# A change to a kernel

A Trainium2 kernel in raw Bass. Each change is traced through the code before it is run; then its result is given, and at the end why.

## The inputs

From the reference program:

~~~python
kernel_name = 'mk_decoder_postln_d1_seqx_r8_e1b203'
~~~

The reference program's inputs, by name, type and shape:

~~~text
x: float32 [1, 1024, 128]
ctx_1024: float32 [1, 6404, 128]
mask_SxS2_ik0: int32 [1024, 6404]
L0_attn_Wq: float32 [128, 128]
L0_attn_bq: float32 [128]
L0_attn_Wk: float32 [128, 8]
L0_attn_bk: float32 [8]
L0_attn_Wv: float32 [128, 8]
L0_attn_bv: float32 [8]
L0_attn_Wo: float32 [128, 128]
L0_attn_bo: float32 [128]
L0_xattn_Wq: float32 [128, 128]
L0_xattn_bq: float32 [128]
L0_xattn_Wk: float32 [128, 128]
L0_xattn_bk: float32 [128]
L0_xattn_Wv: float32 [128, 128]
L0_xattn_bv: float32 [128]
L0_xattn_Wo: float32 [128, 128]
L0_xattn_bo: float32 [128]
L0_ffn_router_w: float32 [8, 128]
L0_ffn_router_b: float32 [8]
L0_ffn_expert_w: float32 [8, 128, 128]
L0_ffn_expert_b: float32 [8, 128]
~~~

## The kernel

This version passes the check below. Parts that the changes do not touch are left out, as marked.

~~~python
from contextlib import ExitStack
import concourse.bass as bass
from concourse import mybir
F32 = mybir.dt.float32
F32R = mybir.dt.float32r
BF16 = mybir.dt.bfloat16
I32 = mybir.dt.int32
U32 = mybir.dt.uint32
U8 = mybir.dt.uint8
ALU = mybir.AluOpType
ACT = mybir.ActivationFunctionType
AX = mybir.AxisListType
ds = bass.ds
P = 128
D = 128
Q = 1024
QT = Q // P
# ... lines 18 to 20 left out
KEYS = 6404
KS, KC = 1024, 256
SBLK, CBLK = KS // P, KC // P
NBLK = SBLK + CBLK
NP = -(-(KEYS - KS) // KC)
KPAD = KS + NP * KC
FRONT = KPAD - KEYS
NB = KPAD // P
KUSE = KS + KC
CHUNKS = KPAD // KC
HALFT = KPAD // 2
PROD = 4 * DH
# ... lines 33 to 37 left out
UNITS = 16
SELF_U = 8
RU = 10
SRU = 8
# ... lines 42 to 47 left out
LOWEST = -3.0e38
# ... lines 49 to 84 left out
RT_AT, ST_AT = ring(rt_order, 2), ring(st_order, 3)
FREED = {"rt": ("rt_free", 0), "mrow": ("mrow_free", 1), "mk": ("mk_done", 1),
         "st": ("st_free", 0), "mcol": ("mexp", 1), "mv": ("mv_done", 1)}
# ... lines 88 to 98 left out
def decoder_layer(nc, t, out):
    ctx = ExitStack()
    with ctx:
# ... lines 102 to 109 left out
        x = sb("x", [P, QT, D])
# ... lines 111 to 141 left out
        Vs = sb("Vs", [P, QT, VW])
# ... lines 143 to 145 left out
        mxs = sb("mxs", [P, 2, 2, QT])
        mxc = sb("mxc", [P, 2, 2 + NP, QT])
        finx = sb("finx", [P, QT])
# ... lines 149 to 157 left out
        down = sb("down", [P, NP])
        steer = sb("steer", [1, 2], I32)
        sc1 = sb("sc1", [P, 8])
        stat = sb("stat", [P, QT, 6])
        mv = sb("mv", [P, QT, 2])
        rstd, shift = sb("rstd", [P, QT]), sb("shift", [P, 4])
        lg = sb("lg", [P, 6, QT, E])
        rsm = sb("rsm", [P, 4, QT])
# ... lines 166 to 170 left out
        maskI = [big[:, k * HALFT:(k + 1) * HALFT] for k in range(2)]
        dead8 = big[:, m0:m0 + HALFT // 4].bitcast(U8)
        acc8 = big[:, m0 + HALFT // 4:m0 + 3 * HALFT // 4].bitcast(U8)
        acc = big[:, m0 + 3 * HALFT // 4:m0 + 3 * HALFT // 4 + KPAD // 2].bitcast(BF16)
        kx_hi = big[:, 0:KUSE].bitcast(F32R)
        kx_lo = big[:, KUSE:2 * KUSE].bitcast(F32)
        s0_ = 2 * KUSE
        cdead, cpart, penr = (big[:, s0_ + k * KC:s0_ + (k + 1) * KC].bitcast(F32) for k in range(3))
        fx = big[:, s0_ + 3 * KC:s0_ + 3 * KC + 2 * P].bitcast(F32)
        s1_ = s0_ + 3 * KC + 2 * P
        we = big[:, s1_:s1_ + E * D].bitcast(F32).rearrange("p (e o) -> p e o", e=E)
        s2_ = s1_ + E * D
        G_W = 2 * KUSE
        gint = big[:, s2_:s2_ + G_W].rearrange("p (t k) -> p t k", k=KUSE)
        grow = big[:, s2_ + G_W:s2_ + 2 * G_W].bitcast(BF16).rearrange("p (t k) -> p t k", k=KUSE)
        gcol = big[:, s2_ + 2 * G_W:s2_ + 3 * G_W].bitcast(BF16).rearrange("p (t k) -> p t k", k=KUSE)
        def experts_room(first):
            room = big[:, first:first + 7 * HALF].bitcast(F32)
            return (room[:, 0:4 * HALF].rearrange("p (t e) -> p t e", e=4 * D),
                    room[:, 4 * HALF:6 * HALF].rearrange("p (t e) -> p t e", e=2 * D),
                    room[:, 6 * HALF:7 * HALF].rearrange("p (t e) -> p t e", e=D))
        e_prod, e_two, e_sum = zip(experts_room(0), experts_room(s2_))
        vroom = Vx[:, :, :, :].rearrange("p b h w -> p (b h w)")
        qfull, qlow, qhigh = vroom[:, 0:Q], vroom[:, Q:2 * Q], vroom[:, 2 * Q:3 * Q].bitcast(F32R)
        q0z = [vroom[:, (6 + h) * HALF:(7 + h) * HALF] for h in range(DIRECT)]
        q0hi = [vroom[:, (8 + h) * HALF:(9 + h) * HALF].bitcast(F32R) for h in range(DIRECT)]
        kz, khi = vroom[:, 5 * Q:6 * Q], vroom[:, 6 * Q:7 * Q].bitcast(F32R)
        coefT = prob[0:E, 1, :]
        be_rows = [prob[:, 3 + h, 0:HALF].rearrange("p (t d) -> p t d", d=D) for h in range(2)]
        outs = prob[:, 2, :].rearrange("p (t d) -> p t d", d=D)
        qd = {a: dram(f"qd_{a}", [2, DH, HEADS, Q]) for a in "sx"}
        kd, pd = dram("kd", [HEADS, PROD, KPAD]), dram("pd", [1, KUSE])
        od = {a: dram(f"od_{a}", [UNITS, 4, 32, 256]) for a in "sx"}
        RT = [ps(f"RT{n}", [P, Q]) for n in range(2)]
        ST = [ps(f"ST{n}", [P, 512]) for n in range(3)]
        O = ps("O", [P, 512])
        sems = {n_: sem(n_) for n_ in (
            "in_xT in_w0 in_r in_w in_bo pool_step cst q_clean pen_rows bias_ready bias_moved parts_known "
            "w0_ready warm sel_made k_hi s_k_ready s_k_hi s_k_z s_k_stack s_v_ready vs_made "
# ... lines 210 to 216 stand in the diff
            "we_in shifted router_exp coef coefT bias_copied bias_in f_sum f_var f_std out0_done out_done stored").split()}
        def S(name):
            return sems[name]
        block = ctx.enter_context(nc.Block())
        def half_rows(repeated, f):
            first = (DH - PRODUCTS[f]) % DH
            return repeated.rearrange("p r d -> p (r d)")[:, first:first + 64]
        def q_part(a, f, b, j0, j1):
            r, ph = PRODUCTS[f] + 2 * b * DH, j0 // 8
            return (Qs[r:r + 2 * DH, j0:j1, :].bitcast(F32),
                    qd[a].rearrange("p d (u f) q -> (p d) u f q", f=2)
                    [:, j0 - 8 * ph:j1 - 8 * ph, f, ph * HALF:(ph + 1) * HALF])
        def tokens(ph):
            return slice(ph * HALF, (ph + 1) * HALF)
        def tiles(ph):
            return slice(4 * ph, 4 * ph + 4)
        def at(eng, value):
            return value if isinstance(value, int) else eng.snap(value)
        def wait_count(eng, semaphore, value):
            eng.wait_ge(semaphore, value)
            eng.sem_inc(S("passed"), 1)
        def chainer(eng, name):
            n_ = [0]
            def chain(ins):
                n_[0] += 1
                ins.then_inc(S(name), 1)
                eng.wait_ge(S(name), n_[0])
            return chain
        def chunk_at(eng, i):
            return eng.snap(nc.s_assert_within(eng.snap((NP - 1 - i) * KC), 0, KPAD - KS - KC))
        @block.sync
        def _(sp):
            def load(dst, src, name):
                sp.dma_start(dst, src).then_inc(S(name), 16)
            def row(name):
                return t[name].rearrange("(o f) -> o f", o=1)
            def column(name):
                return t[name].rearrange("(p o) -> p o", o=1)
            for h in range(2):
# ... lines 256 to 267 left out
            def max_rows(G):
                sp.wait_ge(S("mx_copied"), G + 1)
# ... lines 270 to 274 left out
            def o_back(a, ph, units):
# ... lines 276 to 278 left out
                if k > 1:
                    before = ("s0", "s1", "x0")[k - 2]
                    sp.wait_ge(S("rt_free"), number(RT_AT, before + " spread"))
# ... lines 282 to 297 left out
            def gather_x_queries(ph, parts=range(4)):
                if 0 not in parts:
                    for k in parts:
                        load(*q_part("x", k // 2, k % 2, 8 * ph, 8 * ph + 8), "xq_in")
                    return
                sp.wait_ge(S("pv"), 64 * (ph + 1))
# ... lines 304 to 307 left out
                for k in parts:
                    load(*q_part("x", k // 2, k % 2, 8 * ph, 8 * ph + 8), "xq_in")
            def more_keys():
                sp.wait_ge(S("steered"), 1)
                n1 = sp.snap(sp.value_load(steer[0:1, 0:1], min_val=1, max_val=NP))
# ... lines 313 to 328 left out
            for h in range(UNITS):
# ... lines 330 to 344 left out
                if h == 2:
                    load(down[:, :], row("countdown").to_broadcast([P, NP]), "in_w")
# ... lines 347 to 357 left out
                if h in (6, 7, 8):
                    if h == 6:
                        sp.wait_ge(S("rt_free"), number(RT_AT, "k"))
# ... lines 361 to 409 left out
            sp.wait_ge(S("stored"), 16 * QT)
        @block.gpsimd
        def _(pool):
# ... lines 413 to 426 left out
            g_.memset(mhalf[:, :], -0.5).then_inc(S("cst"), 1)
            g_.memset(wcol[:, 0:31], 0.0).then_inc(S("cst"), 1)
            g_.memset(wcol[:, 31:32], 1.0).then_inc(S("cst"), 1)
            g_.memset(wcol[:, 32:63], 0.0).then_inc(S("cst"), 1)
            g_.memset(Qs[:, DIRECT:8, :].bitcast(F32), 0.0).then_inc(S("q_clean"), 1)
            steps = [3]
            def step(ins):
                steps[0] += 1
                ins.then_inc(S("pool_step"), 1)
                pool.wait_ge(S("pool_step"), steps[0])
            def load_mask(m):
                q, w = m // 2, m % 2
                if m >= 2:
                    h = (m - 2) * 3 // 4
                    pool.wait_ge(S("mask_used"), m - 1)
                    if h:
                        pool.wait_ge(S(f"max_in{h % 2}"), 16 * (h // 2 + 1))
                    else:
                        pool.wait_ge(S("q_in"), 16 * 4)
                pool.dma_start(maskI[m % 2], t["mask"][q * P:(q + 1) * P, w * HALFT:(w + 1) * HALFT]) \
                    .then_inc(S(f"mask_in{m % 2}"), 16)
            def stack(o, hi, z, sign, name):
                step(g_.tensor_scalar(hi, hi.bitcast(F32), sign, None, ALU.mult))
                g_.tensor_tensor(o, hi.bitcast(F32), z, ALU.add).then_inc(S(name), 1)
            def normalise(a, ph):
                k, w = NORMS[a, ph], tiles(ph)
                pool.wait_ge(S("var"), 4 * k)
                step(g_.tensor_scalar(rstd[:, w], mv[:, w, 1], EPS, None, ALU.add))
                g_.tensor_tensor(rstd[:, w], rstd[:, w], mhalf[:, :], ALU.pow).then_inc(S("std"), 1)
                pool.wait_ge(S("std"), k)
                for q in range(4 * ph, 4 * ph + 4):
                    g_.tensor_scalar(x[:, q, :], x[:, q, :], mv[:, q, 0:1], rstd[:, q:q + 1],
                                     ALU.subtract, ALU.mult).then_inc(S("xn"), 1)
            def split_max(G):
                pool.wait_ge(S("mx"), G + 1)
                if G:
                    pool.wait_ge(S("mx_turned"), G)
                parts = finx[:, :].rearrange("p (f t) -> p f t", f=2)
                g_.tensor_copy(mxh[:, :, 0, :], parts).then_inc(S("mx_part"), 1)
# ... lines 466 to 471 stand in the diff
                    pool.wait_ge(S("xq_out"), 32 * ph)
                g_.tensor_tensor(xq_low[:, :], xq_full[:, :], xq_high[:, :].bitcast(F32), ALU.subtract) \
                    .then_inc(S("xq_low"), 1)
            def add_bias(rows, w):
                o = x[:, w, :]
                g_.tensor_tensor(o, o, rows.unsqueeze(1).to_broadcast([P, w.stop - w.start, D]), ALU.add) \
                    .then_inc(S("x_bias"), 1)
            def next_bias(ph):
                pool.wait_ge(S("st_ready"), number(ST_AT, f"s{ph} turn"))
                add_bias(bo_sum[:, :], tiles(ph))
            pool.wait_ge(S("s_k_ready"), 1)
            for m in range(2):
                load_mask(m)
            pool.wait_ge(S("s_k_z"), 2)
            pool.wait_ge(S("s_k_hi"), 2)
            pool.wait_ge(S("s_k_stack"), 1)
            stack(Kself[:, HALF:Q], khi[:, HALF:Q], kz[:, HALF:Q], rowk[:, 6:7], "s_k_stack")
            pool.wait_ge(S("q0_hi"), 2)
            pool.wait_ge(S("q0_z"), 2)
            pool.wait_ge(S("q0_stack"), 1)
            stack(Qs[:, 1, :], q0hi[1], q0z[1], rowk[:, 7:8], "q0_stack")
            for h in range(2):
                pool.wait_ge(S("q_full"), h + 1)
                pool.wait_ge(S("q_high"), h + 1)
                g_.tensor_tensor(qlow[:, tokens(h)], qfull[:, tokens(h)], qhigh[:, tokens(h)].bitcast(F32), ALU.subtract) \
                    .then_inc(S("q_low"), 1)
            for m in range(2 * QT):
                q, w = m // 2, m % 2
                if m in MAX_AHEAD:
                    split_max(MAX_AHEAD[m])
                sums = acc8[:, w * HALFT:(w + 1) * HALFT]
                pool.wait_ge(S(f"mask_in{m % 2}"), 16 * (m // 2 + 1))
                if m >= 3:
                    pool.wait_ge(S("mask_added"), m)
                g_.tensor_scalar(sums if q == 0 else dead8, maskI[m % 2].bitcast(U32), 1.0, 0.0, ALU.min, ALU.max) \
                    .then_inc(S("mask_used"), 1)
                if m in MAX_BETWEEN:
                    split_max(MAX_BETWEEN[m])
                if q:
                    pool.wait_ge(S("mask_used"), m + 1)
                    g_.tensor_tensor(sums.bitcast(I32), sums.bitcast(I32), dead8.bitcast(I32), ALU.add) \
                        .then_inc(S("mask_added"), 1)
                else:
                    pool.sem_inc(S("mask_added"), 1)
                if m in MAX_BEHIND:
                    split_max(MAX_BEHIND[m])
                if m + 2 < 2 * QT:
                    load_mask(m + 2)
                if m in (3, 4):
                    pool.wait_ge(S("parts_known"), 1)
                    g_.tensor_copy((Kr, Kc)[m - 3][:, :], rowk[:, 2:3].to_broadcast([P, KUSE])).then_inc(S("k_clean"), 1)
                if m == 5:
                    for f in range(2):
                        g_.tensor_copy(sel[:, :, f, :, :], ident[0:64, 0:64].rearrange("p (u f j) -> p j f u", f=2, j=4)
                                       [:, :, f, :].unsqueeze(3).to_broadcast([64, 4, 8, DH])).then_inc(S("sel_made"), 1)
                if m == 6:
                    pool.wait_ge(S("in_bo"), 48)
                    add_bias(bo["s"][:, :], slice(0, QT))
                if m == 7:
                    pool.wait_ge(S("in_w"), 16 * 15)
                    g_.tensor_copy(bv_wide[:, :], bv_x[:, :].to_broadcast([P, P])).then_inc(S("bias_tile"), 1)
                if m == 13:
                    pool.wait_ge(S("q_out"), 64)
                    pool.wait_ge(S("kd_out"), 64)
# ... lines 536 to 542 stand in the diff
            split_max(12)
            low_x_queries(0)
            pool.wait_ge(S("st_free"), number(ST_AT, "bias"))
            step(g_.tensor_tensor(bo_sum[:, :], bo_sum[:, :], bo["x"][:, :], ALU.add))
            next_bias(0)
            split_max(13)
            pool.wait_ge(S("steered"), 1)
            g_.tensor_scalar(penr, cdead, sc1[:, 0:1], None, ALU.mult).then_inc(S("pen_made"), 1)
            n1 = pool.snap(pool.value_load(steer[0:1, 0:1], min_val=1, max_val=NP))
            n = pool.snap(n1 + 1)
            slow = pool.snap(pool.value_load(steer[0:1, 1:2], min_val=0, max_val=1))
            def norm_work(j):
                if j == 1:
                    normalise("s", 1)
                if j == 2:
                    low_x_queries(1)
                    next_bias(1)
                if j == 9:
                    normalise("x", 0)
            def head_rows(U, f):
                return kd[2 * (U % 8) + f]
            def usual():
                def load_rows(U, part):
                    w = (slice(0, 512), slice(512, KS), slice(KS, KUSE))[part]
                    if U and part < 2:
                        pool.wait_ge(S("rt_ready"), number(RT_AT, ("row", SELF + RU * (U - 1) + (3, 7)[part])))
                    elif U:
                        pool.wait_ge(S("mrow_ready"), number(RT_AT, ("row", SELF + RU * (U - 1) + 9)))
                    for f in range(2):
                        r = PRODUCTS[f]
                        pool.dma_start(Kr[r:r + PROD, w].bitcast(F32), head_rows(U, f)[:, w]).then_inc(S(f"kr{part}"), 16)
                def load_cols(j, half):
                    w = slice(half * KUSE // 2, (half + 1) * KUSE // 2)
                    if j and half == 0:
                        pool.wait_ge(S("st_ready"), number(ST_AT, (X(j - 1, 4), 1)))
                    elif j:
                        pool.wait_ge(S("mcol"), number(ST_AT, (X(j - 1, 9), 1)))
                    for f in range(2):
                        r = PRODUCTS[f]
                        pool.dma_start(Kc[r:r + PROD, w].bitcast(F32), head_rows(j, f)[:, w]).then_inc(S(f"kc{half}"), 16)
                def stage_v(j, half):
                    w, h = slice(5 * half, 5 * half + 5), 2 * (j % 8)
                    if j and half == 0:
                        pool.wait_ge(S("pv"), PV[X(j - 1, 4)])
                    elif j:
                        pool.wait_ge(S("mpv"), CBLK * (j + 1))
                    g_.tensor_copy(vst[:, w, :, :], Vx[:, w, h:h + 2, :]).then_inc(S(f"vs{half}"), 1)
                pool.dma_start(ctxm[:, :], t["ctxT"][:, (NP - 1) * KC:NP * KC]).then_inc(S("mctx"), 16)
                load_rows(0, 0)
                load_rows(0, 1)
                split_max(14)
                load_cols(0, 0)
                stage_v(0, 0)
                split_max(15)
                pool.wait_ge(S("kd_more"), 65)
                load_rows(0, 2)
                load_cols(0, 1)
                pool.wait_ge(S("mv_done"), 2)
# ... lines 601 to 606 stand in the diff
                    if j:
                        load_cols(j, 1)
                        stage_v(j, 1)
                    if j + 2 < UNITS:
# ... lines 611 to 618 stand in the diff
                        load_rows(j + 3, 0)
            def any_keys():
                def places(i):
                    return slice(0, KS) if i is None else ds(pool.snap(i * KC + KS), KC)
                def fetch(dst, view, ph, i, count):
                    w, keys = (slice(0, KS), slice(KPAD - KS, KPAD)) if i is None else \
                        (slice(KS, KUSE), ds(chunk_at(pool, i), KC))
                    for h in range(2):
                        pool.dma_start(gint[:, :, w], t["mask"].rearrange("(t p) k -> p t k", p=P)
                                       [:, 4 * ph + 2 * h:4 * ph + 2 * h + 2, keys]).then_inc(S(view + "_in"), 16)
                        wait_count(pool, S(view + "_in"), at(pool, count * 32 + (16 * h + 16)))
                        g_.tensor_scalar(dst[:, 2 * h:2 * h + 2, w], gint[:, :, w], 0.0, None, ALU.is_equal) \
                            .then_inc(S(view + "_ready"), 1)
                        wait_count(pool, S(view + "_ready"), at(pool, count * 2 + (h + 1)))
                def rows_of(U, i, count):
                    if not isinstance(count, int):
                        wait_count(pool, S("rows_done"), count)
                    w = slice(0, KS) if i is None else slice(KS, KUSE)
                    for f in range(2):
                        r = PRODUCTS[f]
                        pool.dma_start(Kr[r:r + PROD, w].bitcast(F32), head_rows(U, f)[:, places(i)]) \
                            .then_inc(S("kr0"), 16)
                    fetch(grow, "grow", U // 8, i, count)
                def cols_of(j, i, count):
                    if not isinstance(count, int):
                        wait_count(pool, S("cols_done"), count)
                    w = slice(0, KS) if i is None else slice(KS, KUSE)
                    for f in range(2):
                        r = PRODUCTS[f]
                        pool.dma_start(Kc[r:r + PROD, w].bitcast(F32), head_rows(j, f)[:, places(i)]) \
                            .then_inc(S("kc0"), 16)
                    h = 2 * (j % 8)
                    if i is None:
                        g_.tensor_copy(vst[:, 0:SBLK, :, :], Vx[:, 0:SBLK, h:h + 2, :]).then_inc(S("vs0"), 1)
                    else:
                        g_.tensor_copy(vst[:, SBLK:NBLK, :, :], Vx[:, ds(pool.snap(i * CBLK + SBLK), CBLK), h:h + 2, :]) \
                            .then_inc(S("vs0"), 1)
                    fetch(gcol, "gcol", j // 8, i, count)
                split_max(14)
                with pool.Fori(0, n1) as i:
                    wait_count(pool, S("mkv"), pool.snap(i + 1))
                    pool.dma_start(ctxm[:, :], t["ctxT"][:, ds(chunk_at(pool, i), KC)]).then_inc(S("mctx"), 16)
                wait_count(pool, S("kd_more"), pool.snap(n1 * 64 + 1))
                wait_count(pool, S("mv_done"), n)
                rows_of(0, None, 0)
                split_max(15)
                cols_of(0, None, 0)
                for U in range(UNITS + 1):
                    j = U - 1
                    if U < UNITS:
                        with pool.Fori(0, n1) as i:
                            rows_of(U, i, pool.snap(n * U + i + 1))
                        if U + 1 < UNITS:
                            rows_of(U + 1, None, pool.snap(n * (U + 1)))
# ... lines 673 to 678 stand in the diff
                            cols_of(j, i, pool.snap(n * j + i + 1))
                        if j + 1 < UNITS:
                            cols_of(j + 1, None, pool.snap(n * (j + 1)))
            pool.wait_ge(S("st_free"), number(ST_AT, "v1"))
            before = steps[0]
            with pool.If(slow == 0):
# ... lines 685 to 690 stand in the diff
            def upper_experts(ph, q0, q1):
                pool.wait_ge(S("st_free"), number(ST_AT, f"u{4 * ph + q1 - 1}"))
                w = slice(q0, q1)
                add(e_two[ph][:, w, :], e_prod[ph][:, w, 0:2 * D], e_prod[ph][:, w, 2 * D:4 * D])
                add(e_sum[ph][:, w, :], e_two[ph][:, w, 0:D], e_two[ph][:, w, D:2 * D])
            pool.wait_ge(S("o_copied"), 2 * UNITS)
            for q in range(2, 4):
                pool.dma_start(aTr[P - DH - 64 * (1 - q // 2):P - 64 * (1 - q // 2), (q % 2) * 256:(q % 2 + 1) * 256],
                               osb[32 * q:32 * q + DH, 1, :]).then_inc(S("o_last"), 16)
            upper_experts(0, 0, 2)
            pool.wait_ge(S("st_free"), number(ST_AT, "b0"))
            pool.wait_ge(S("f_sum"), 4 * 4)
            add(x[:, 0:4, :], x[:, 0:4, :], be_rows[0])
            upper_experts(0, 2, 4)
            pool.wait_ge(S("xn"), 16)
            g_.tensor_tensor(x[:, 0:4, :], x[:, 0:4, :], e_sum[0][:, :, :], ALU.add).then_inc(S("bias_in"), 1)
            pool.wait_ge(S("f_var"), 4)
            step(g_.tensor_scalar(rstd[:, 0:4], mv[:, 0:4, 1], EPS, None, ALU.add))
            step(g_.tensor_tensor(rstd[:, 0:4], rstd[:, 0:4], mhalf[:, :], ALU.pow))
            for q in range(4):
                g_.tensor_scalar(outs[:, q, :], x[:, q, :], mv[:, q, 0:1], rstd[:, q:q + 1], ALU.subtract, ALU.mult) \
                    .then_inc(S("out0_done"), 1)
            upper_experts(1, 0, 1)
            upper_experts(1, 1, 2)
            pool.sem_inc(S("bias_in"), 1)
            upper_experts(1, 2, 3)
            pool.sem_inc(S("bias_in"), 1)
        @block.vector
        def _(dve):
            v = nc.vector
            marked = [0]
            def mark(ins):
                marked[0] += 1
                ins.then_inc(S("dve_chain"), 1)
            def settle():
                dve.wait_ge(S("dve_chain"), marked[0])
            def ch(ins):
                mark(ins)
                settle()
# ... lines 730 to 742 left out
            for f in range(2):
                r = PRODUCTS[f]
                parts = ident[:, r:r + PROD].rearrange("p (a w d) -> p a w d", a=2, w=2)
                mark(v.tensor_reduce(rowc[:, f, 0:1], ident[:, r:r + 2 * DH], AX.X, ALU.add))
                mark(v.tensor_reduce(rowc[:, f, 1:2], ident[:, r + 2 * DH:r + PROD], AX.X, ALU.add))
                mark(v.tensor_tensor(rowc[:, f, 2:3], ident[:, 66 * f:66 * f + 1], ident[:, 66 * f + 33:66 * f + 34],
                                     ALU.add))
                mark(v.tensor_reduce(rowc[:, f, 3:4], parts[:, :, 0, :], AX.XY, ALU.add))
                mark(v.tensor_reduce(rowc[:, f, 4:5], parts[:, :, 1, :], AX.XY, ALU.add))
                mark(v.tensor_copy(rowc[:, f, 5:6], ident[:, PENROWS[f]:PENROWS[f] + 1]))
            settle()
            ch(v.tensor_tensor(rowk[:, 0:6], rowc[:, 0, :], rowc[:, 1, :], ALU.add))
            dve.sem_inc(S("parts_known"), 1)
            mark(v.tensor_tensor(rowk[:, 6:7], rowk[:, 0:1], rowk[:, 1:2], ALU.subtract))
            mark(v.tensor_tensor(rowk[:, 7:8], rowk[:, 3:4], rowk[:, 4:5], ALU.subtract))
            mark(v.tensor_scalar(rowk[:, 8:9], rowk[:, 4:5], SCALE, None, ALU.mult))
            settle()
            dve.wait_ge(S("bias_ready"), 1)
            ch(v.tensor_copy(krep[:, :], O[:, 0:1]))
            mark(v.tensor_scalar(kcon[:, :], krep[:, :], rowk[:, 1:2], rowk[:, 2:3], ALU.mult, ALU.add))
            ch(v.tensor_scalar(qrep[:, :], O[:, 1:1 + DIRECT], SCALE, None, ALU.mult))
            mark(v.tensor_scalar(qcon[:, :], qrep[:, :], rowk[:, 4:5], rowk[:, 5:6], ALU.mult, ALU.add))
            settle()
            dve.sem_inc(S("bias_moved"), 1)
            dve.wait_ge(S("s_k_ready"), 1)
            v.tensor_scalar(kz[:, 0:HALF], ST[1][:, :], rowk[:, 1:2], kcon[:, 0:1], ALU.mult, ALU.add) \
                .then_inc(S("s_k_z"), 1)
            dve.wait_ge(S("q0_hi"), 1)
            dve.wait_ge(S("q0_z"), 1)
            v.scalar_tensor_tensor(out=Qs[:, 0, :], in0=q0hi[0].bitcast(F32), scalar=rowk[:, 7:8], in1=q0z[0],
                                   op0=ALU.mult, op1=ALU.add).then_inc(S("q0_stack"), 1)
            dve.wait_ge(S("s_k_z"), 1)
            dve.wait_ge(S("s_k_hi"), 1)
            v.scalar_tensor_tensor(out=Kself[:, 0:HALF], in0=khi[:, 0:HALF].bitcast(F32), scalar=rowk[:, 6:7],
                                   in1=kz[:, 0:HALF], op0=ALU.mult, op1=ALU.add).then_inc(S("s_k_stack"), 1)
            dve.wait_ge(S("in_r"), 48)
            v.tensor_scalar(bq["s"][:, :], bq["s"][:, :], SCALE, None, ALU.mult).then_inc(S("bias_moved"), 1)
            def ready(key):
                dve.wait_ge(S("rt_ready"), number(RT_AT, key))
# ... lines 782 to 791 stand in the diff
                bank = ready(("row", r))
                freed(v.tensor_reduce(mxs[:, h % 2, c2, :].rearrange("p (f t) -> p f t", f=2)[:, :, q],
                                      bank[:, :].rearrange("p (f k) -> p f k", f=2), AX.X, ALU.max))
                if r == SELF_U:
                    dve.wait_ge(S("s_v_ready"), 1)
                    settle()
                    v.tensor_tensor(Vs[:, :, 0:DH], ST[2][:, 0:QT * DH].rearrange("p (b d) -> p b d", d=DH),
                                    bv_s[:, :].unsqueeze(1).to_broadcast([P, QT, DH]), ALU.add) \
# ... lines 800 to 813 stand in the diff
                    dve.wait_ge(S("mx_init"), 1)
                if u < SRU:
                    freed(max_of(ready(("row", r)), mxc[:, U % 2, u // 4, :], u))
                    return
                if u > SRU:
                    return
                done = dve.snap(n1 * (2 * U))
                with dve.Fori(0, n1) as i:
                    for k in range(2):
                        wait_count(dve, S("mrow_ready"), dve.snap(done + i * 2 + (k + 1)))
                        max_of(RT[RT_AT["row", r + k][2]], mxc[:, U % 2, ds(dve.snap(i + 2), 1), :]
# ... lines 825 to 831 stand in the diff
                dve.wait_ge(S("k_hi"), 1)
                freed(v.scalar_tensor_tensor(out=kz, in0=src, scalar=bk_x[:, 0:1], in1=khi.bitcast(F32),
                                             op0=ALU.add, op1=ALU.subtract))
            def more_keys():
                w = slice(KS, KUSE)
                src = RT[RT_AT["km"][2]][:, 0:KC]
                with dve.Fori(0, n1) as i:
                    wait_count(dve, S("mk_ready"), dve.snap(i + 1))
                    wait_count(dve, S("kd_more"), dve.snap(i * 64 + 1))
                    v.tensor_scalar(kx_hi[:, w], src, bk_x[:, 0:1], None, ALU.add).then_inc(S("mk_hi"), 1)
                    wait_count(dve, S("mk_hi"), dve.snap(i + 1))
                    v.scalar_tensor_tensor(out=kx_lo[:, w], in0=src, scalar=bk_x[:, 0:1], in1=kx_hi[:, w].bitcast(F32),
                                           op0=ALU.add, op1=ALU.subtract).then_inc(S("mk_done"), 1)
            def count_flags():
                M = ready("count")
                mark(v.tensor_scalar(cdead, M[:, 0:KC], 0.0, None, ALU.is_equal))
                mark(v.tensor_reduce(fl[:, 0:1], M[:, 0:KC], AX.X, ALU.max))
                dve.wait_ge(S("dve_chain"), marked[0] - 1)
                freed(v.scalar_tensor_tensor(out=cpart, in0=M[:, 0:KC], scalar=float(Q), in1=cdead,
                                             op0=ALU.is_equal, op1=ALU.add))
                dve.wait_ge(S("rt_free"), number(RT_AT, "count"))
                ch(v.tensor_reduce(fl[:, 1:2], cpart, AX.X, ALU.min))
                ch(v.tensor_scalar(fl[:, 1:2], fl[:, 1:2], -1.0, 1.0, ALU.mult, ALU.add))
                for k in range(2):
                    v.tensor_scalar(fx[:, k * P:(k + 1) * P], ident[:, :], fl[:, k:k + 1], None, ALU.mult) \
                        .then_inc(S("flags"), 1)
            def steering():
                M = ready("flags")
                live = M[:, 0:P].rearrange("p (g k) -> p k g", g=4)[:, 0:7, :]
                mark(v.tensor_reduce(sc1[:, 0:1], M[:, 0:P], AX.X, ALU.max))
                mark(v.scalar_tensor_tensor(out=sm[:, :].rearrange("p (k g) -> p k g", g=4), in0=live, scalar=0.0,
                                            in1=downx[:, :].rearrange("p (k g) -> p k g", g=4), op0=ALU.is_gt, op1=ALU.mult))
                freed(v.tensor_reduce(sc1[:, 1:2], M[:, P:2 * P], AX.X, ALU.max))
                settle()
                mark(v.tensor_reduce(sc1[:, 2:3], sm[:, :], AX.X, ALU.max))
                ch(v.tensor_scalar(sc1[:, 3:4], sc1[:, 0:1], 0.0, None, ALU.is_equal))
                dve.wait_ge(S("rt_free"), number(RT_AT, "flags"))
                ch(v.scalar_tensor_tensor(out=sc1[:, 4:5], in0=sc1[:, 1:2], scalar=0.0, in1=sc1[:, 3:4],
                                          op0=ALU.is_gt, op1=ALU.max))
                ch(v.scalar_tensor_tensor(out=sc1[:, 5:6], in0=sc1[:, 4:5], scalar=float(NP), in1=sc1[:, 2:3],
# ... lines 872 to 877 left out
                dve.sem_inc(S("steered"), 1)
# ... lines 879 to 892 left out
            def residual(a, ph):
# ... lines 894 to 897 left out
                dve.wait_ge(S("rt_free"), number(RT_AT, f"{a}{ph} y"))
# ... lines 899 to 905 left out
            def router_max(ph):
# ... lines 907 to 909 left out
                dve.wait_ge(S("rt_free"), number(RT_AT, f"x{ph} logits"))
                ch(v.tensor_reduce(rsm[:, 0, w], lg[:, 0, w], AX.X, ALU.max))
                v.tensor_tensor(lg[:, 1, w], lg[:, 0, w], bc(rsm[:, 0, w]), ALU.subtract).then_inc(S("shifted"), 1)
                ch(v.tensor_tensor(lg[:, 3, w], lg[:, 0, w], bc(rsm[:, 0, w]), ALU.is_equal))
                ch(v.tensor_tensor(lg[:, 3, w], lg[:, 3, w], down[:, NP - E:NP].unsqueeze(1).to_broadcast([P, 4, E]),
                                   ALU.mult))
                ch(v.tensor_reduce(rsm[:, 1, w], lg[:, 3, w], AX.X, ALU.max))
                ch(v.tensor_tensor(lg[:, 4, w], lg[:, 3, w], bc(rsm[:, 1, w]), ALU.is_equal))
            def router_weights(ph):
                w = tiles(ph)
                dve.wait_ge(S("router_exp"), ph + 1)
                ch(v.tensor_reduce(rsm[:, 2, w], lg[:, 2, w], AX.X, ALU.add))
# ... lines 922 to 924 left out
            def lower_experts(k):
# ... lines 926 to 936 left out
                dve.sem_inc(S("rt_free"), 1)
            def last_upper_experts():
# ... lines 939 to 946 left out
                dve.sem_inc(S("rt_free"), 1)
            n1 = None
            for s in range(-LEAD, STEPS):
                r = s + LEAD
                if s == KV:
                    dve.wait_ge(S("steered"), 1)
                    n1 = dve.snap(dve.value_load(steer[0:1, 0:1], min_val=1, max_val=NP))
                    dve.sem_inc(S("mrow_free"), 1)
                    dve.sem_inc(S("kd_more"), 1)
# ... lines 956 to 960 left out
                if s == 70:
# ... lines 962 to 964 left out
                    mark(v.tensor_copy(downx[:, 0:NP], down[:, :]))
# ... lines 966 to 1014 left out
            dve.wait_ge(S("rt_free"), number(RT_AT, "b1"))
# ... lines 1016 to 1033 left out
        def _(act):
            def first_query(h):
                act.wait_ge(S("q0_ready"), h + 1)
                src = (ST[0], O)[h]
                nc.scalar.activation(q0hi[h], src[:, :], ACT.Identity, bias=qrep[:, h:h + 1], scale=SCALE) \
                    .then_inc(S("q0_hi"), 1)
                nc.scalar.activation(q0z[h], src[:, :], ACT.Identity, bias=qcon[:, h:h + 1], scale=rowk[:, 8:9]) \
                    .then_inc(S("q0_z"), 1)
            def ready(key):
                act.wait_ge(S("st_ready"), number(ST_AT, key))
                return ST[ST_AT[key][2]]
            def freed(ins):
                ins.then_inc(S("st_free"), 1)
            def max_copy(G, bank=None):
                act.wait_ge(S("mx_turned"), G + 1)
# ... lines 1049 to 1051 left out
                nc.scalar.copy(mxr[:, G % 2, :], turned).then_inc(S("mx_copied"), 1)
            def copy_o(G):
                act.wait_ge(S("pv"), SELF_U * (G + 1))
# ... lines 1055 to 1085 left out
            def more_columns(j):
                before = act.snap(n1 * j)
                with act.Fori(0, n1) as i:
                    done = act.snap(before + i)
                    for k in range(2 * CBLK):
                        b, f = SBLK + k // 2, k % 2
                        s = X(j, b)
                        if f == 0:
                            act.wait_ge(S("pv"), PV[s - SLOTS])
# ... lines 1095 to 1098 left out
            def exponential(s, f):
                bank = ready((s, f))
                if f == 0:
                    if s - SLOTS in PV:
                        act.wait_ge(S("pv"), PV[s - SLOTS])
# ... lines 1104 to 1134 left out
            for s in range(STEPS):
                G = s // SELF_U if s < SELF else UNITS + (s - SELF) // NBLK
                first = s % SELF_U == 0 if s < SELF else (s - SELF) % NBLK == 0
                if s == 43:
                    act.wait_ge(S("rt_ready"), number(RT_AT, "k"))
# ... lines 1140 to 1149 left out
                if s == KV:
                    act.wait_ge(S("steered"), 1)
                    n1 = act.snap(act.value_load(steer[0:1, 0:1], min_val=1, max_val=NP))
# ... lines 1153 to 1173 left out
            def upper_part(q):
                bank = ready(f"u{q}")
                act.wait_ge(S("coef"), q // 4 + 1)
                for e in range(4):
                    ins = nc.scalar.activation(e_prod[q // 4][:, q % 4, e * D:(e + 1) * D], bank[:, e * D:(e + 1) * D],
                                               ACT.Identity, scale=lg[:, 5, q, 4 + e:5 + e])
                freed(ins)
# ... lines 1181 to 1215 left out
        def _(pe):
            mmul = nc.tensor.matmul
            pe.sem_inc(S("mexp"), 1)
            pe.sem_inc(S("mpv"), CBLK)
            pe.sem_inc(S("mkv"), 1)
            pe.sem_inc(S("mk_done"), 1)
            pe.sem_inc(S("mv_done"), 1)
# ... lines 1223 to 1238 left out
            def rt_done(ins):
                ins.then_inc(S("rt_ready"), 1)
            def st_done(ins):
                ins.then_inc(S("st_ready"), 1)
# ... lines 1243 to 1253 left out
            def project_values_s(b0, b1):
# ... lines 1255 to 1259 left out
                if b1 == QT:
                    mm.then_inc(S("s_v_ready"), 1)
            def turn_max(G, bank=None):
                pe.wait_ge(S("mx_split"), G + 1)
# ... lines 1264 to 1268 left out
                mm.then_inc(S("mx_turned"), 1)
# ... lines 1270 to 1310 left out
            def self_values(c):
# ... lines 1312 to 1314 left out
                pe.wait_ge(S("st_free"), number(ST_AT, (c, 1)))
                add_values([Vs[:, b, :]] * 2, c % SLOTS, g if b == 0 else None).then_inc(S("pv"), 1)
# ... lines 1317 to 1358 left out
            def project_out(a, ph, w):
                o = rt_place(f"{a}{ph} y")
                pe.wait_ge(S("rt_free"), number(RT_AT, f"{a}{ph} spread"))
# ... lines 1362 to 1370 left out
            def have_turned(a, ph):
                pe.wait_ge(S("st_free"), number(ST_AT, f"{a}{ph} turn"))
# ... lines 1373 to 1402 left out
            def expert_biases(ph):
                o = rt_place("b1") if ph else st_place("b0")
                pe.wait_ge(S("st_free"), number(ST_AT, f"c{ph}"))
# ... lines 1406 to 1445 left out
            for s in range(KV):
# ... lines 1447 to 1470 left out
                if s in TURN:
                    pe.wait_ge(S("mx_copied"), TURN[s] + 1)
# ... lines 1473 to 1475 left out
            n1 = pe.snap(pe.value_load(steer[0:1, 0:1], min_val=1, max_val=NP))
            n = pe.snap(n1 + 1)
            slow = pe.snap(pe.value_load(steer[0:1, 1:2], min_val=0, max_val=1))
            def row_products(o, U, u, f, gen):
                if u < SRU:
                    parts = [(u % 4, slice(512 * (u // 4), 512 * (u // 4) + 512), 0)]
                else:
                    parts = [(2 * (u - SRU) + k, slice(KS, KUSE), KC * k) for k in range(2)]
                for q, w, c in parts:
# ... lines 1485 to 1498 left out
            def cross(gen):
# ... lines 1500 to 1506 left out
                def row(r, f):
# ... lines 1508 to 1518 left out
                    if not f:
                        mm.then_inc(S("rt_ready" if u < SRU else "mrow_ready"), 1)
# ... lines 1521 to 1523 left out
                def more_rows(U, before):
                    with pe.Fori(0, n1) as i:
                        have_rows(pe.snap(n * U + i + 2))
                        done = pe.snap(n1 * U + i)
                        pe.wait_ge(S("rt_free"), before)
# ... lines 1529 to 1535 left out
                def col(s, f):
# ... lines 1537 to 1545 left out
                    mm.then_inc(S("st_ready" if b < SBLK else "mcol"), 1)
                def values(s):
# ... lines 1548 to 1555 left out
                    mm.then_inc(S("pv" if b < SBLK else "mpv"), 1)
                def more_cols(j, before):
                    with pe.Fori(0, n1) as i:
                        have_cols(pe.snap(n * j + i + 2))
                        done = pe.snap((n1 * j + i) * (2 * CBLK))
                        pe.wait_ge(S("st_free"), before)
# ... lines 1562 to 1573 left out
                def chunks():
# ... lines 1575 to 1579 left out
                    with pe.Fori(0, n1) as i:
# ... lines 1581 to 1583 left out
                        pe.wait_ge(S("rt_free"), number(RT_AT, ("row", KV + LEAD - 1)))
                        pe.wait_ge(S("st_free"), number(ST_AT, (KV - 1, 1)))
# ... lines 1586 to 1590 left out
                for s in range(KV, STEPS):
# ... lines 1592 to 1626 left out
                    if s in TURN:
                        pe.wait_ge(S("mx_copied"), TURN[s] + 1)
# ... lines 1629 to 1662 left out
def kernel(**inputs):
# ... lines 1664 to 1669 left out
    laid = {
# ... lines 1671 to 1678 left out
        "countdown": np.arange(NP, 0, -1).astype(np.float32),
# ... lines 1680 to 1690 left out
~~~

## The check

Each version is built for the chip and then run in the instruction-level simulator with its race detector on. The run must end, and the outputs must be finite and agree with the reference within bounds. A version can fail by a data race, a semaphore race, a deadlock, NaN or inf, wrong values, a read of memory that it has not written, or a refusal by the build. The simulator fills memory that was never written with NaN and refuses most reads of bytes that still belong to an earlier tile. The race detector takes semaphore waits and drains, with what follows from them, as order. Queue order serves between TensorE's matmuls and transposes, except in the row-tile case below; on another engine it does not order a compute instruction's write after an earlier compute instruction's read, whatever the distance. It also counts as data races, when nothing orders them, two engines on one PSUM bank and 32-partition quadrant, reads included; two matmuls from different row tiles of one tiling mode into one bank and quadrant; and two Pool instructions in which different Q7 cores both read or both write the same 16 partitions, the cores being counted from each operand's start partition. A wait on an engine's compute instruction covers its earlier compute instructions. Most reads of SBUF or PSUM bytes last written under another tensor's name are refused, padding included.

## Change 1, to the kernel above

~~~diff
--- before.py
+++ after.py
@@ -210,7 +210,7 @@
             "q0_ready q0_hi q0_z q0_stack q_ready q_full q_high q_low q_out q_in0 q_in "
             "mask_in0 mask_in1 mask_used mask_added mask_counts flags steered pen_made pen_out pen_in "
             "ctx_in kd_out kd_more k_clean vx_ones kr0 kr1 kr2 kc0 kc1 vs0 vs1 mx_init x_bias bias_tile dve_chain "
-            "rt_ready rt_free st_ready st_free pv mx mx_part mx_split mx_turned mx_copied max_in0 max_in1 "
+            "rt_ready rt_free st_ready st_free pv mx mx_merged mx_part mx_split mx_turned mx_copied max_in0 max_in1 "
             "o_copied o_in0 o_in1 o_back o_last den_in rden var std std1 xn xq_high xq_low xq_out xq_in "
             "mkv mctx mk_hi mk_ready mk_done mv_ready mv_done mrow_ready mrow_free mcol mexp mpv rows_done cols_done "
             "grow_in grow_ready gcol_in gcol_ready passed "
@@ -466,6 +466,22 @@
                 pool.wait_ge(S("mx_part"), G + 1)
                 g_.tensor_tensor(mxh[:, :, 1, :], parts, mxh[:, :, 0, :].bitcast(F32), ALU.subtract) \
                     .then_inc(S("mx_split"), 1)
+            merged = [0]
+            def merge_max(U, parts):
+                pool.wait_ge(S("mx"), UNITS + U + 1)
+                pool.wait_ge(S("mx_split"), UNITS + U)
+                M = mxc[:, U % 2, :, :]
+                for k in range(0, parts - 1, 2):
+                    for c in range(QT):
+                        before = M[:, 0, c:c + 1] if k == 0 else finx[:, c:c + 1]
+                        if k + 2 < parts:
+                            ins = g_.tensor_scalar(finx[:, c:c + 1], before, M[:, k + 1, c:c + 1], M[:, k + 2, c:c + 1],
+                                                   ALU.min, ALU.min)
+                        else:
+                            ins = g_.tensor_scalar(finx[:, c:c + 1], before, M[:, k + 1, c:c + 1], None, ALU.min)
+                        ins.then_inc(S("mx_merged"), 1)
+                        merged[0] += 1
+                    pool.wait_ge(S("mx_merged"), merged[0])
             def low_x_queries(ph):
                 pool.wait_ge(S("st_free"), number(ST_AT, f"s{ph} q"))
                 if ph:
@@ -536,7 +552,7 @@
                     g_.tensor_copy(Vx[:, :, :, DH:VW], real[:, :].unsqueeze(2).unsqueeze(3).to_broadcast([P, NB, HEADS, 1])) \
                         .then_inc(S("vx_ones"), 1)
                 if m == 9:
-                    g_.memset(mxc[:, :, :, :], LOWEST).then_inc(S("mx_init"), 1)
+                    g_.memset(mxc[:, :, :, :], -LOWEST).then_inc(S("mx_init"), 1)
             normalise("s", 0)
             pool.wait_ge(S("mask_added"), 2 * QT)
             g_.tensor_copy(acc, acc8).then_inc(S("mask_counts"), 1)
@@ -601,6 +617,7 @@
                 stage_v(0, 1)
                 for part in range(3):
                     load_rows(1, part)
+                merge_max(0, 3)
                 split_max(UNITS)
                 load_rows(2, 0)
                 for j in range(UNITS):
@@ -611,8 +628,9 @@
                         load_rows(j + 2, 1)
                         load_rows(j + 2, 2)
                     if j + 1 < UNITS:
+                        merge_max(j + 1, 3)
+                        split_max(UNITS + j + 1)
                         load_cols(j + 1, 0)
-                        split_max(UNITS + j + 1)
                         stage_v(j + 1, 0)
                     norm_work(j)
                     if j + 3 < UNITS:
@@ -673,6 +691,7 @@
                     if j >= 0:
                         norm_work(j)
                     if U < UNITS:
+                        merge_max(U, 2 + NP)
                         split_max(UNITS + U)
                     if j >= 0:
                         with pool.Fori(0, n1) as i:
@@ -685,6 +704,7 @@
                 usual()
             with pool.Else():
                 steps[0] = before
+                merged[0] = 0
                 any_keys()
             def add(o, a, b):
                 step(g_.tensor_tensor(o, a, b, ALU.add))
@@ -782,10 +802,6 @@
                 return RT[RT_AT[key][2]]
             def freed(ins):
                 ins.then_inc(S("rt_free"), 1)
-            def whole_max(G, parts):
-                if G:
-                    dve.wait_ge(S("mx_split"), G)
-                v.tensor_reduce(finx[:, :], parts.rearrange("p c f -> p f c"), AX.X, ALU.max, negate=True).then_inc(S("mx"), 1)
             def self_max(r):
                 h, u = r // SELF_U, r % SELF_U
                 c2, q = u // 4, u % 4
@@ -800,14 +816,17 @@
                         .then_inc(S("vs_made"), 1)
                 if u == SELF_U - 1:
                     dve.wait_ge(S("rt_free"), number(RT_AT, ("row", r)))
-                    whole_max(h, mxs[:, h % 2, :, :])
+                    if h:
+                        dve.wait_ge(S("mx_split"), h)
+                    v.tensor_reduce(finx[:, :], mxs[:, h % 2, :, :].rearrange("p c f -> p f c"), AX.X, ALU.max, negate=True) \
+                        .then_inc(S("mx"), 1)
             def max_of(bank, o, u):
                 o = o.rearrange("p (f t) -> p f t", f=2)
                 src = bank[:, :].rearrange("p (f k) -> p f k", f=2)
                 if u < SRU:
-                    return v.tensor_reduce(o[:, :, u % 4], src, AX.X, ALU.max)
+                    return v.tensor_reduce(o[:, :, u % 4], src, AX.X, ALU.max, negate=True)
                 return v.tensor_reduce(o[:, :, 2 * (u - SRU):2 * (u - SRU) + 2],
-                                       src.rearrange("p f (t k) -> p f t k", t=2), AX.X, ALU.max)
+                                       src.rearrange("p f (t k) -> p f t k", t=2), AX.X, ALU.max, negate=True)
             def cross_max(r):
                 U, u = (r - SELF) // RU, (r - SELF) % RU
                 if r == SELF:
@@ -825,7 +844,7 @@
                                .rearrange("p o f -> p (o f)"), SRU + k).then_inc(S("mrow_free"), 1)
                 dve.wait_ge(S("rt_free"), number(RT_AT, ("row", r - 1)))
                 wait_count(dve, S("mrow_free"), dve.snap(n1 * (2 * U + 2) + 1))
-                whole_max(UNITS + U, mxc[:, U % 2, :, :])
+                dve.sem_inc(S("mx"), 1)
             def last_keys():
                 dve.wait_ge(S("in_w"), 16 * 15)
                 src = ready("k")[:, 0:KS]
~~~

### Trace

1. The hunks in order.
   - Semaphore list: adds `mx_merged`.
   - Pool: new `merge_max(U, parts)`, which reads `mxc[:, U % 2]`, writes `finx`, increments `mx_merged`, and waits on `mx` and `mx_split`.
   - m == 9: `mxc` is filled with `-LOWEST` instead of `LOWEST`.
   - `usual()`: `merge_max(0, 3)` before `split_max(UNITS)`. In the j loop, `merge_max(j + 1, 3)` and the split now come before `load_cols(j + 1, 0)`.
   - `any_keys()`: `merge_max(U, 2 + NP)` before the split. The Else resets `merged[0]`.
   - Vector: `whole_max` is removed and inlined for self heads. `max_of` negates. Cross units end with `dve.sem_inc(S("mx"), 1)` and no longer wait on `mx_split`.

2. Semaphore budget. The string lists 12+10+11+10+16+12+15+14+5+13 = 118 names before the change and 119 after. The Trainium skill gives 256 per core. No SBUF is added.

3. Shapes in `merge_max`. NP = ceil(5380/256) = 22, so `mxc` is [P, 2, 24, 8].
   - parts = 3: `range(0, 2, 2)` gives k = 0 only. 2 < 3 holds, so slots 0, 1 and 2 are merged with min, min.
   - parts = 24: k = 0, 2, ..., 22. At k = 0 it takes slots 0, 1, 2. At k = 10 it takes finx, 11, 12. At k = 22 it takes finx and 23, and 24 < 24 is false, so the one-scalar form runs.
   
   Every slot is taken once and index 24 is never touched.

4. Operand legality. Each instruction has a [P,1] fp32 input, one or two [P,1] fp32 pointer scalars and an SBUF output, all starting at partition 0. `normalise` already issues Pool `tensor_scalar` with two pointer scalars, and `penr` uses one pointer and None. ALU.min is already used on Pool. Nothing touches PSUM. Each Q7 core works on its own 16 partitions for every operand, so no cross-core sharing arises.

5. Arithmetic. Each cross slot now holds -max(bank). The min of negated maxima equals the negated max, which is what `negate=True` used to put in `finx`. Do unused slots spoil the min? They hold +3.0e38, finite in fp32 and never below a real value. Do self heads still get the right sign? `self_max` writes `mxs` without negation and negates once in the final reduce, as before. Both branches of `max_of` (u < 8 and the two-tile form) gained the negation, so no slot is left with the old sign.

6. In `usual`, is a slot beyond 2 ever needed? Pool's `usual` loads only the rows of `KUSE` = KS + KC, one chunk, so only i = 0 writes slot 2. The `slow` computation is left out, but the branch itself feeds just one additional chunk per unit. Slots 0 to 2 are the whole set.

7. Vector to Pool, reads of `mxc`. At u = 8 the Vector code waits `rt_free` for row r-1 (u = 7) and `mrow_free >= n1*(2U+2)+1`, then runs `dve.sem_inc(S("mx"), 1)`. The Trainium skill warns that an increment on the sequencer is no completion signal for engine work in flight. Here both waits are on engine-attached increments of the last writes: u = 7 covers slots 0 and 1, and `mrow_free` covers the Fori slots. So the bare increment follows the landed writes. `merge_max` waits `mx >= UNITS + U + 1`: 17 for U = 0 and 32 for U = 15.

8. Could `mx` = 17 arrive with head 15's reduce outstanding? That reduce carries its own increment, and the `rt_free` wait at r = 136 is met by later Vector instructions, whose completion covers the earlier reduce. The count rises in order, so no different increment can meet the wait. The memset is ordered as well: Vector waits `mx_init` before its first cross write.

9. `finx` hazards. Head 15's write is covered by `mx >= 17`. Pool's own earlier reads in `split_max` are covered by `mx_split >= UNITS + U`: 16 at U = 0, after `split_max(15)`, and 17 at U = 1, after `split_max(16)`. Within a round, the eight instructions use distinct columns. Between rounds `pool.wait_ge(S("mx_merged"), merged[0])` waits for 8, 16, and so on. The last such wait precedes the split's read. Vector writes `finx` only for self heads, which still wait `mx_split >= h`.

10. The riskiest place: `mxc` has two halves, Pool reads half U % 2, and Vector rewrites it for unit U+2 with no direct wait on Pool. What orders that write?
    - `usual`: `merge_max(0, 3)` ends in a wait and precedes `load_rows(2, 0)`. At iteration j, `merge_max(j + 1, 3)` precedes `load_rows(j + 3, 0)`. So for U = j+1 the first rows of U+2 are fetched only after the merge completed. Row u = 0 of U+2 needs columns 0:512, part 0, filled by exactly that load. Load, `kr0`, matmul, `rt_ready`, then Vector's `ready(("row", r))` forms the chain.
    - `any_keys`: `merge_max(U, 24)` is in iteration U, while `rows_of(U + 2, None, ...)` is in iteration U+1.
    
    The body of PE's row wait is left out. The data dependency on `Kr` requires it in both versions, as no row product could otherwise be ordered behind its DMA. The write after read closes through that chain, for U = 13 to 15 as well as for U = 0.

11. What else did the removed `mx_split` waits give Vector? The surviving wait at head 15 is `mx_split >= 15`, satisfied by `split_max(14)`. That lies behind `normalise("s", 0)`, `low_x_queries(0)`, `next_bias(0)` and the `penr` read, so those stay covered. Later Pool work that shares buffers with Vector is `normalise("s", 1)` and `next_bias(1)` (x, mv tiles 4 to 7) and `normalise("x", 0)`. Their handshakes are `xn`, `x_bias` and later `bias_in`. Vector's `residual` waits are left out, so this place is closed only as far as the named semaphores allow. Adding to x needs the bias and normalised values anyway, a read dependency of its own. This keeps some doubt.

12. Does moving `load_cols(j + 1, 0)` create a cycle? The merge at iteration j needs unit j+1's rows. Their loads were issued earlier: part 0 at j-2, parts 1 and 2 at j-1 or in this iteration's preceding `load_rows(j + 2, ...)` order. Columns of j+1 need the max of unit j+1 before their exponentials, so PE must already have run those rows before it depends on the moved load. For j = 0 rows(1, *) are issued before the loop. For j = 14 rows(15, *) were issued by iteration 13. The split also needs `mx_turned >= UNITS + j + 1`, unit j's turn, which precedes its columns. LEAD is left out, but the row-before-column order is forced by the max itself. `split_max` already waited for the same `mx` value before `stage_v` and `norm_work`, so only the one load is delayed. No cycle shows.

13. The counter over the If/Else: `usual` leaves merged at 128, and the Else resets it to 0, so `any_keys` waits from 8 up to 16*12*8 = 1536. Only one branch runs, and nothing after it reads the counter. The closing line is `merged[0] = 0`.

14. Weighing. Values, indices, counts and the new handshake close. The riskiest access is Vector's overwrite of `mxc[:, U % 2]` for unit U+2, closed by `load_rows(j + 3, 0)` and `rows_of(U + 2, None, ...)` standing after the waited merge. Remaining doubt is a race through unprinted Vector code that had leaned on the removed wait. The forecast is a pass.

Verdict before the run: it passes the check (chance of passing: 85 in 100).

### Result

The version passed the check. It also gave the right result on a Trainium2 chip.

## Why change 1 passed

A near version deadlocked:

~~~text
DeadlockException: Deadlock detected!
simulate(): machine quiescent with 27 timeline(s) still parked — deadlock:
  core 0 I-10193: parked on SemWait { wait: SyncWait { sync_type: semaphore, id: 206, ant_name: Some("shifted"), wait_mode: sem_ge_imm, wait_value: Some(2), wait_reg: None }, receive_overhead_ns: 8 }
  core 0 I-14322: parked on SemWait { wait: SyncWait { sync_type: semaphore, id: 208, ant_name: Some("coef"), wait_mode: sem_ge_imm, wait_value: Some(2), wait_reg: None }, receive_overhead_ns: 29 }
[cut]
~~~

From that version to this one:

~~~diff
--- before.py
+++ after.py
@@ -211,5 +211,5 @@
             "mask_in0 mask_in1 mask_used mask_added mask_counts flags steered pen_made pen_out pen_in "
             "ctx_in kd_out kd_more k_clean vx_ones kr0 kr1 kr2 kc0 kc1 vs0 vs1 mx_init x_bias bias_tile dve_chain "
-            "rt_ready rt_free st_ready st_free pv mx mx_part mx_split mx_turned mx_copied max_in0 max_in1 "
+            "rt_ready rt_free st_ready st_free pv mx mx_merged mx_part mx_split mx_turned mx_copied max_in0 max_in1 "
             "o_copied o_in0 o_in1 o_back o_last den_in rden var std std1 xn xq_high xq_low xq_out xq_in "
             "mkv mctx mk_hi mk_ready mk_done mv_ready mv_done mrow_ready mrow_free mcol mexp mpv rows_done cols_done "
@@ -467,4 +467,5 @@
                 g_.tensor_tensor(mxh[:, :, 1, :], parts, mxh[:, :, 0, :].bitcast(F32), ALU.subtract) \
                     .then_inc(S("mx_split"), 1)
+            merged = [0]
             def merge_max(U, parts):
                 pool.wait_ge(S("mx"), UNITS + U + 1)
@@ -479,5 +480,7 @@
                         else:
                             ins = g_.tensor_scalar(finx[:, c:c + 1], before, M[:, k + 1, c:c + 1], None, ALU.min)
-                    step(ins)
+                        ins.then_inc(S("mx_merged"), 1)
+                        merged[0] += 1
+                    pool.wait_ge(S("mx_merged"), merged[0])
             def low_x_queries(ph):
                 pool.wait_ge(S("st_free"), number(ST_AT, f"s{ph} q"))
@@ -702,4 +705,5 @@
             with pool.Else():
                 steps[0] = before
+                merged[0] = 0
                 any_keys()
             def add(o, a, b):
~~~

The easiest place to break is the Python count behind a semaphore wait when `pool.If(slow == 0)` and its Else issue different numbers of increments. `usual()` merges in 16 rounds (one for each of 16 units). `any_keys()` has 16 × 12 = 192.

The near version ended each round with `step(ins)`, so these rounds entered `steps[0]`. `normalise` adds 2 steps in either branch, giving `before` + 18 against `before` + 194. The Else is traced last, so the later `add` calls wait on `pool_step` for 176 increments more than `usual()` supplies. This rule comes from the code: one traced number must hold after both branches.

The message shows waits for `shifted` and `coef` to reach 2. They are likely downstream of the stopped Pool queue. The printed part names neither `pool_step` nor the branch taken.

Here `ins.then_inc(S("mx_merged"), 1)` and `pool.wait_ge(S("mx_merged"), merged[0])` keep the merges on their own semaphore. `merged[0] = 0` restarts its count for the Else, and nothing after the branches waits on it. `steps[0]` again ends at `before` + 2 in both branches.

The trace in hindsight. Step 13 decided it: it resets the count per branch and finds that "nothing after it reads the counter". It did not mention that `steps` is read later, and step 14 ranked the `mxc` overwrite as riskier.
Step 10 is false in "for U = 13 to 15 as well": the last overwrite is unit 15 over unit 13, since units 16 and 17 do not exist.
Step 12 is false in "or in this iteration's preceding `load_rows(j + 2, ...)`": those are unit j+2's rows. Unit j+1's parts 1 and 2 were loaded at j-1 (before the loop for j = 0).
Steps 6, 10, 11 and 12 rested partly on left-out lines (`slow`, PE's row waits, `residual`, LEAD). The pass settles step 11's doubt for the checker on the branch run.

To carry over. When a change adds counted increments inside a runtime If and Else, total them per branch: any Python-side count used by a wait after the branches must end equal in both, or the new increments need a semaphore that no later wait uses.
